# A change to a kernel

A Trainium2 kernel in raw Bass. Each change is traced through the code before it is run; then its result is given, and at the end why.

## The inputs

From the reference program:

~~~python
kernel_name = 'mk_lm_tower_d1_tok_ids1024_r4_e8c4a8'
~~~

The reference program's inputs, by name, type and shape:

~~~text
x: int32 [1, 2048]
L0_tok_weight: float32 [32000, 256]
L0_attn_w_cq: float32 [256, 96]
L0_attn_g_qnorm: float32 [96]
L0_attn_w_dq_nope: float32 [96, 512]
L0_attn_w_dq_rope: float32 [96, 1024]
L0_attn_w_ckv: float32 [256, 32]
L0_attn_g_kvnorm: float32 [32]
L0_attn_w_dk_nope: float32 [32, 512]
L0_attn_w_dv: float32 [32, 512]
L0_attn_w_krope: float32 [256, 64]
L0_attn_w_imp: float32 [256, 1]
L0_attn_w_selk: float32 [256, 1536]
L0_attn_w_selv: float32 [256, 512]
L0_attn_w_wink: float32 [256, 1536]
L0_attn_w_winv: float32 [256, 512]
L0_attn_w_gate: float32 [256, 3]
L0_attn_w_proj: float32 [512, 256]
L0_ffn_router_w: float32 [8, 256]
L0_ffn_w_gate: float32 [8, 512, 256]
L0_ffn_w_up: float32 [8, 512, 256]
L0_ffn_w_down: float32 [8, 256, 512]
~~~

## The kernel

This version passes the check below. Parts that the changes do not touch are left out, as marked.

~~~python
from contextlib import ExitStack
import concourse.bass as bass
from concourse import mybir
F32 = mybir.dt.float32
F32R = mybir.dt.float32r
BF16 = mybir.dt.bfloat16
I32 = mybir.dt.int32
ALU = mybir.AluOpType
ACT = mybir.ActivationFunctionType
AX = mybir.AxisListType
P = 128
T = 2048
# ... lines 13 to 24 left out
CH = 512
NJ = T // CH
WINDOW, SELECT, LATENT = 0, 1, 2
NB = 3
GATE = {LATENT: 0, SELECT: 1, WINDOW: 2}
# ... lines 30 to 42 left out
        self.eng, self.sem, self.base, self.n, self.after = eng, sem, base, 0, after
# ... lines 44 to 60 left out
def embed(nc, g, a, x, weight):
# ... lines 62 to 67 left out
    with ExitStack() as ctx:
# ... lines 69 to 194 left out
            pe.wait_ge(s["scale"], 1)
            nc.tensor.matmul(pt[:, 0:1], g.ones[:], tot[:], start=True, stop=True).then_inc(s["pe"], 1)
        @block.vector
        def _(dve):
            for n in range(NCHUNK):
                dve.wait_ge(ld[n % BUF], 16 * (n // BUF + 1))
                nc.vector.tensor_reduce(part[:, NCHUNK + n:NCHUNK + n + 1], wbuf[:, n % BUF, SPLIT:W], axis=AX.X,
                                        op=ALU.add, apply_absolute_value=True).then_inc(s["dve"], 1)
                if n == NCHUNK - 3:
                    dve.wait_ge(s["wdhi"], 1)
                    nc.vector.tensor_tensor(g.wd_lo[QL:P], wd[QL:P], g.wd_hi[QL:P].bitcast(F32), ALU.subtract).then_inc(s["wdlo"], 1)
            v = Count(dve, s["v"])
            dve.wait_ge(s["act"], NCHUNK)
            dve.wait_ge(s["dve"], NCHUNK)
            nc.vector.tensor_reduce(tot[:], part[:], axis=AX.X, op=ALU.add).then_inc(s["scale"], 1)
            dve.wait_ge(s["pe"], 1)
            v.add(nc.vector.tensor_scalar(scale[:, 0:1], pt[:, 0:1], 1.0 / (VOCAB * C), 1e-5, ALU.mult, ALU.max))
            v.wait()
            v.add(nc.vector.reciprocal(scale[:, 1:2], scale[:, 0:1]))
            v.wait()
            v.add(nc.vector.reciprocal(g.inv[:], scale[:, 1:2]))
            dve.wait_ge(s["gather"], 16 * NT)
            def threshold(j):
                c = slice(4 * j, 4 * j + 4)
                v.add(nc.vector.tensor_scalar(below[:, c, :], rows[:, c, :], scale[:, 1:2], -0.5, ALU.mult, ALU.is_lt))
                v.wait()
                v.add(nc.vector.tensor_scalar(rows[:, c, :], rows[:, c, :], scale[:, 1:2], 0.5, ALU.mult, ALU.is_gt))
                v.wait()
                for t in range(4 * j, 4 * j + 4):
                    nc.vector.scalar_tensor_tensor(rows[:, t, :], rows[:, t, :], 1.0, below[:, t, :], ALU.mult, ALU.subtract,
                                                   accum_out=g.ksum[:, t:t + 1]).then_inc(s["tern"], 1)
            def center(j):
                c = slice(4 * j, 4 * j + 4)
                dve.wait_ge(s["tern"], 4 * j + 4)
                nc.vector.tensor_scalar(mean[:, c], g.ksum[:, c], -1.0 / C, None, ALU.mult).then_inc(s["mean"], 1)
                dve.wait_ge(s["mean"], j + 1)
                for t in range(4 * j, 4 * j + 4):
                    v.add(nc.vector.tensor_scalar(g.U[:, t, :], rows[:, t, :], mean[:, t:t + 1], None, ALU.add))
            threshold(0)
            for j in range(1, NJ):
                threshold(j)
                center(j - 1)
            center(NJ - 1)
            v.wait()
            dve.wait_ge(s["wdlo"], 1)
def merge(*streams):
    out = [((n + 0.5) / len(s), k, t) for k, s in enumerate(streams) for n, t in enumerate(s)]
    return [t for _, _, t in sorted(out, key=lambda x: x[:2])]
EARLY = 6
def front_tasks():
    kw = [("kw", j, part) for j in range(NJ) for part in (1, 2)]
    kr = [("kr", j, n) for j in range(NJ) for n in range(2)]
    values = lambda b: [("v", b, t) for t in range(NT)]
    first = [("kw", j, 0) for j in range(NJ)]
    ranks = [("rank", c, 0) for c in range(NT)]
    second = merge(kw[:4] + [("lt", j, 0) for j in range(NJ)] + kr + kw[4:], values(WINDOW))
    half = len(second) // 2
    second = second[:half] + merge(second[half:], ranks[:EARLY])
    third = merge(ranks[EARLY:] + [None] * 4, [("q", j, part) for j in range(NJ) for part in range(3)] + [None] * 4,
                  [("kn", m, j) for m in range(NG) for j in range(NJ)] + values(LATENT))
    return first + second + [t for t in third if t]
TASKS = front_tasks()
TIMES = [t for t in TASKS if t[0] != "rank"]
TN = {t: n for n, t in enumerate(TIMES)}
RING = 6
READ_BY = {t: "x_act" if t[0] in ("v", "kn") or t[:1] + t[2:] == ("q", 0) else "x_dve" for t in TIMES}
READ_NO = {t: sum(READ_BY[u] == READ_BY[t] for u in TIMES[:n + 1]) for n, t in enumerate(TIMES)}
def products(t):
    kind, _, part = t
    if kind == "kn" or (kind in ("q", "kw") and part == 0):
        return [(t, 0)]
    if kind in ("q", "kw") and part == 2:
        return [(t, 1), (t, 2)]
    return [(t, 0)] if kind == "kr" and part == 1 else []
MADE = [o for t in TASKS for o in products(t)]
MN = {o: n for n, o in enumerate(MADE)}
NO = 3
def maker(o):
    (kind, _, part), r = o
    return "full_act" if kind == "kn" or (kind == "q" and r == 0) else "full_dve" if kind == "kw" and r == 0 else "full_pool"
# ... lines 275 to 280 stand in the diff
        uT = tile("uT", [P, KC, T], F32R)
        lat_hi, lat_lo = tile("lat_hi", [P, T], F32R), tile("lat_lo", [P, T], F32R)
        cos, sin, cos_a, sin_a = g.cos, g.sin, tile("cos_a", [P, T]), tile("sin_a", [P, T])
        row = tile("row_all", [P, T])
        sm = tile("sm", [P, NT, NS])
        ss = tile("lat_ss", [P, 2, NT])
        krot = tile("krot", [P, NT, ROPE])
        var, std, inv2 = tile("var_u", [P, NT]), tile("std_u", [P, NT]), tile("inv2", [P, 1])
        turn_r = tile("turn_row", [NT, 2, P])
        less = tile("less", [P, 2, T], BF16)
        equal = tile("equal", [P, 2, P], BF16)
        turned = tile("turned0", [P, 4, CH])
        full = tile("full0", [P, NO, CH])
        st_hi, st_lo = tile("st_hi0", [P, NO, CH], F32R), tile("st_lo0", [P, NO, CH], F32R)
        values = g.scratch[:].rearrange("p n (h t d) -> p n h t d", h=H, d=DV)
        bank = [ctx.enter_context(nc.psum_tensor(f"b_ps{i}", [P, CH], F32)) for i in range(8)]
        s = {k: nc.alloc_semaphore("b_" + k) for k in
             ("var", "std", "rt", "rstd", "tr", "ut", "turn_r", "turn_c", "row0", "row1", "row0_in", "row1_in", "sm", "smev", "imp", "ca", "rot", "gt",
              "ls", "lrt", "lat", "lhi", "llo", "v", "x", "x_act", "x_dve", "less", "rank", "turn", "full_act", "full_dve", "full_pool",
              "up", "low", "st0", "st1", "st2", "ust", "tst", "lst", "vst0", "vst1", "ranks")}
        block = ctx.enter_context(nc.Block())
        def x_done(eng, t):
            eng.wait_ge(s["x"], TN[t] + 1)
        def turn_done(eng, n):
            if n >= 0:
                last = products(TURNS[n])[-1]
                eng.wait_ge(s["full_pool"], MAKE_NO[last])
        def full_free(eng, n):
            if n >= NO:
                eng.wait_ge(s["low"], n - NO + 1)
        def rows_of(o):
            return ROPE if o[0][0] == "kr" else P
        @block.sync
        def _(sp):
            def row_trip(n):
                sp.wait_ge(s["turn_c"], n + 1)
                sp.dma_start(g.row_dram[n:n + 1, :].rearrange("o (t p) -> (o t) p", p=P), turn_r[:, n, :]).then_inc(s[f"row{n}"], 16)
                sp.wait_ge(s[f"row{n}"], 16)
                if n:
                    sp.wait_ge(s["ca"], 2)
                    sp.wait_ge(s["x_dve"], READ_NO["kw", NJ - 1, 0])
                sp.dma_start(row[:], g.row_dram[n:n + 1, :].to_broadcast([P, T])).then_inc(s[f"row{n}_in"], 16)
            def store(o):
                (kind, i, j), r = o
                n = MN[o]
                sp.wait_ge(s["low"], n + 1)
                for h, half in enumerate((st_hi, st_lo)):
                    if kind == "kn":
                        dst = g.kn_dram[h, i * P:(i + 1) * P, j * CH:(j + 1) * CH]
                    elif kind == "kr":
                        dst = g.kr_dram[h, :, i * CH:(i + 1) * CH]
                    else:
                        dst = (g.q_dram if kind == "q" else g.kw_dram)[h, 0, r, :, i * CH:(i + 1) * CH]
                    sp.dma_start(dst, half[0:rows_of(o), n % NO, :].bitcast(F32)).then_inc(s[f"st{n % NO}"], 16)
            def store_values(b, half):
                sp.wait_ge(s["x_act"], READ_NO["v", b, 8 * half + 7])
                sp.dma_start(g.v_dram[1 if b == WINDOW else 0, :, :, half * 8 * DV:(half + 1) * 8 * DV].rearrange("h p n -> p h n"),
                             values[:, half].rearrange("p h t d -> p h (t d)")).then_inc(s[f"vst{half}"], 16)
            row_trip(0)
            sp.wait_ge(s["ut"], 8)
            for j in range(NJ):
                sp.dma_start(g.ut_dram[j], uT[:, :, j * CH:(j + 1) * CH].bitcast(F32)).then_inc(s["ust"], 16)
            row_trip(1)
            for j in range(NJ):
                for n, tab in enumerate((cos_a, sin_a)):
                    sp.dma_start(g.tab_dram[j, :, n * CH:(n + 1) * CH], tab[:, j * CH:(j + 1) * CH]).then_inc(s["tst"], 16)
            for n, t in enumerate(TASKS):
                if n >= 2:
                    for o in products(TASKS[n - 2]):
                        store(o)
                if t == ("q", 0, 0):
                    sp.wait_ge(s["llo"], NJ)
                    for j in range(NJ):
                        for i, half in enumerate((lat_hi, lat_lo)):
                            sp.dma_start(g.lat_dram[j, :, i * CH:(i + 1) * CH], half[0:QL, j * CH:(j + 1) * CH].bitcast(F32)).then_inc(s["lst"], 16)
                before = TASKS[n - 1]
                if n and before[0] == "v" and before[2] % 8 == 7:
                    store_values(before[1], before[2] // 8)
            for t in TASKS[-2:]:
                for o in products(t):
                    store(o)
            if TASKS[-1][0] == "v":
                store_values(LATENT, 1)
            sp.wait_ge(s["ust"], 16 * NJ)
            sp.wait_ge(s["tst"], 32 * NJ)
            sp.wait_ge(s["lst"], 32 * NJ)
            for n in range(2):
                sp.wait_ge(s[f"vst{n}"], 32)
            for n in range(NO):
                sp.wait_ge(s[f"st{n}"], 32 * len(range(n, len(MADE), NO)))
        @block.gpsimd
        def _(pool):
            pool.wait_ge(s["row0_in"], 16)
            nc.gpsimd.tensor_tensor(sin_a[:], sin[:], row[:], ALU.mult).then_inc(s["ca"], 1)
            nc.gpsimd.tensor_tensor(cos_a[:], cos[:], row[:], ALU.mult).then_inc(s["ca"], 1)
            lowered = 0
            def lower(upto):
                for n in range(lowered, upto):
                    r = rows_of(MADE[n])
                    pool.wait_ge(s["up"], n + 1)
                    nc.gpsimd.tensor_tensor(st_lo[0:r, n % NO, :], full[0:r, n % NO, :], st_hi[0:r, n % NO, :].bitcast(F32), ALU.subtract).then_inc(s["low"], 1)
                return max(lowered, upto)
            made = 0
            behind = [0, 0]
            for t in TASKS:
                lowered = lower(behind.pop(0))
                if t in TURN_NO:
                    pool.wait_ge(s["turn"], TURN_NO[t] + 1)
                    if t[0] == "kr":
                        sums = [(0, 1, ALU.add)]
                    else:
                        sums = [(0, 2, ALU.subtract), (1, 3, ALU.add)]
                    for o, (x, y, op) in zip(products(t), sums):
                        n, r = MN[o], rows_of(o)
                        full_free(pool, n)
                        nc.gpsimd.tensor_tensor(full[0:r, n % NO, :], turned[0:r, x, :], turned[0:r, y, :], op).then_inc(s["full_pool"], 1)
                made += len(products(t))
                behind.append(made)
            lowered = lower(len(MADE))
            pool.wait_ge(s["low"], len(MADE))
        @block.tensor
        def _(pe):
            for n in range(8):
                kc, j = divmod(n, NJ)
                if n >= 4:
                    pe.wait_ge(s["ut"], n - 3)
                for q in range(4):
                    last = nc.tensor.transpose(bank[n % 4][:, q * P:(q + 1) * P],
                                               g.U[:, 4 * j + q, kc * P:(kc + 1) * P].bitcast(F32), g.ident[:])
                last.then_inc(s["tr"], 1)
            pe.wait_ge(s["rstd"], 1)
            nc.tensor.transpose(bank[6][0:NT, 0:P], g.rstd[:], g.ident[:]).then_inc(s["turn_r"], 1)
            pe.wait_ge(s["ut"], 8)
            for t in range(NT):
                if t >= 2:
                    pe.wait_ge(s["smev"], t - 1)
                for kc in range(KC):
                    for w in (g.wsm_hi, g.wsm_lo):
# ... lines 419 to 424 stand in the diff
            pe.wait_ge(s["turn_c"], 2)
            pe.wait_ge(s["smev"], NT)
            for t in range(NT):
# ... lines 428 to 433 stand in the diff
                                            start=(c == 0 and t == 0), stop=False)
                    if t == c:
                        last = nc.tensor.matmul(bank[7][:, t:t + 1], equal[:, c % 2, :], g.ones16[:], start=False, stop=(c == NT - 1))
                last.then_inc(s["rank"], 1)
            def ring_task(t):
# ... lines 439 to 444 stand in the diff
                if kind == "kw":
                    cols = slice(j * P, (j + 1) * P)
                    for kc in range(KC):
                        for w in range(2):
                            last = nc.tensor.matmul(b[:], g.wkw0[:, w, kc, cols], uT[:, kc, i * CH:(i + 1) * CH],
                                                    start=(kc == 0 and w == 0), stop=(kc == KC - 1 and w == 1))
                elif kind == "v" and i == WINDOW:
                    for kc in range(KC):
                        for w in (g.wv_hi, g.wv_lo):
                            last = nc.tensor.matmul(b[:], uT[:, kc, j * P:(j + 1) * P], w[:, kc, :],
                                                    start=(kc == 0 and w is g.wv_hi), stop=(kc == KC - 1 and w is g.wv_lo))
                elif kind == "kr":
                    pe.wait_ge(s["rot"], 2)
                    src = sm[:, :, KR0:KR0 + ROPE] if j == 0 else krot[:]
                    for q in range(4):
                        last = nc.tensor.transpose(b[0:ROPE, q * P:(q + 1) * P], src[:, 4 * i + q, :], g.ident[:])
                elif kind == "lt":
                    pe.wait_ge(s["lat"], 1)
                    for q in range(4):
                        last = nc.tensor.transpose(b[:, q * P:(q + 1) * P], sm[:, 4 * i + q, 0:P], g.ident[:])
                elif kind == "v":
                    pe.wait_ge(s["llo"], NJ)
                    for m, (l, w) in enumerate(((lat_hi, g.wd_hi), (lat_hi, g.wd_lo), (lat_lo, g.wd_hi))):
                        last = nc.tensor.matmul(b[:], l[QL:P, j * P:(j + 1) * P], w[QL:P, 0, :], start=(m == 0), stop=(m == 2))
                elif kind == "kn":
                    pe.wait_ge(s["llo"], NJ)
                    for m, (w, l) in enumerate(((g.wd_hi, lat_hi), (g.wd_hi, lat_lo), (g.wd_lo, lat_hi))):
                        last = nc.tensor.matmul(b[:], w[QL:P, 1, i * P:(i + 1) * P], l[QL:P, j * CH:(j + 1) * CH], start=(m == 0), stop=(m == 2))
                else:
                    pe.wait_ge(s["llo"], NJ)
                    cols = slice(j * P, (j + 1) * P)
                    c = slice(i * CH, (i + 1) * CH)
                    for m, (w, l) in enumerate(((0, lat_hi), (0, lat_lo), (1, lat_hi))):
                        last = nc.tensor.matmul(b[:], g.wq0[:, w, cols], l[0:QL, c], start=(m == 0), stop=(m == 2))
                last.then_inc(s["x"], 1)
            for t in TASKS:
                if t[0] != "rank":
                    ring_task(t)
                elif t[1]:
                    count_ranks(t[1] - 1)
            count_ranks(NT - 1)
        @block.scalar
        def _(act):
            act.wait_ge(s["std"], 1)
            nc.scalar.activation(std[:], var[:], ACT.Sqrt).then_inc(s["rt"], 1)
            for n in range(0, 8, 2):
                kc, j = divmod(n, NJ)
                act.wait_ge(s["tr"], n + 1)
                if n:
                    act.wait_ge(s["ut"], n)
                nc.scalar.copy(uT[:, kc, j * CH:(j + 1) * CH], bank[n % 4][:]).then_inc(s["ut"], 1)
            act.wait_ge(s["rstd"], 1)
            for t in range(NT):
                act.wait_ge(s["sm"], t + 1)
                nc.scalar.activation(sm[:, t, :], bank[4 + t % 2][:, 0:NS], ACT.Copy, scale=g.rstd[:, t:t + 1]).then_inc(s["smev"], 1)
            raised = 0
            def raise_up(upto):
                for n in range(raised, upto):
                    o = MADE[n]
                    r = rows_of(o)
                    if n >= NO:
                        act.wait_ge(s[f"st{n % NO}"], 32 * (n // NO))
                    act.wait_ge(s[maker(o)], MAKE_NO[o])
                    nc.scalar.copy(st_hi[0:r, n % NO, :], full[0:r, n % NO, :]).then_inc(s["up"], 1)
                return max(raised, upto)
            made = 0
            for n, t in enumerate(TASKS):
                kind, i, j = t
                if n == 3:
                    act.wait_ge(s["ls"], 1)
                    nc.scalar.activation(ss[:], ss[:], ACT.Sqrt).then_inc(s["lrt"], 1)
                b = bank[TN[t] % RING] if t in TN else None
                if kind == "v":
                    half = j // 8
                    x_done(act, t)
                    if i == LATENT and j % 8 == 0:
                        act.wait_ge(s[f"vst{half}"], 16)
                    nc.scalar.activation(values[:, half, :, j % 8, :], b[:].rearrange("p (h d) -> p h d", h=H), ACT.Copy,
                                         scale=g.rstd[:, j:j + 1] if i == WINDOW else 1.0).then_inc(s["x_act"], 1)
                elif kind == "lt":
# ... lines 525 to 537 left out
        def _(dve):
# ... lines 539 to 604 left out
            for n, t in enumerate(TASKS):
                kind, i, j = t
# ... lines 607 to 611 left out
                if kind == "rank":
                    compare(i)
                elif kind == "kw" and j == 0:
# ... lines 615 to 621 left out
                elif kind in ("kw", "q") and j:
                    cs, sn = (cos, sin) if kind == "q" else (cos_a, sin_a)
                    x_done(dve, t)
                    if kind == "kw":
                        dve.wait_ge(s["ca"], 2)
                    if j == 1:
                        turn_done(dve, TURN_NO[kind, i, 2] - 1)
# ... lines 629 to 633 left out
                elif kind == "kr":
                    x_done(dve, t)
                    if j == 0:
                        turn_done(dve, TURN_NO[kind, i, 1] - 1)
# ... lines 638 to 641 left out
                elif kind == "lt":
# ... lines 643 to 649 left out
            dve.wait_ge(s["rank"], NT)
            v.add(nc.vector.tensor_copy(g.ranks[:], bank[7][:, 0:NT]))
            v.wait()
def select(nc, g, a):
    with ExitStack() as ctx:
        tile = lambda n, s, d=F32: ctx.enter_context(nc.sbuf_tensor(n, s, d))
        flag = tile("flag", [P, NT])
        run = tile("flag_run", [P, NT])
        zero = tile("zero16", [P, NT])
        pos = tile("pos", [P, NT])
        hot = tile("hot", [P, NT, KEEP], F32R)
        sel_rstd = tile("sel_rstd", [KEEP, 1])
        selT = tile("selT", [P, KC, KEEP])
        wk = tile("wselk", [P, KC, H * DQK])
        wv = tile("wselv", [P, KC, H * DV])
        ktm = tile("ks_tok", [KEEP, H, DQK])
        krt = tile("ks_rot", [KEEP, H, DQK])
        kt1, kt2 = tile("ks_t1", [KEEP, H, HALF]), tile("ks_t2", [KEEP, H, HALF])
        kt3, kt4 = tile("ks_t3", [KEEP, H, HALF]), tile("ks_t4", [KEEP, H, HALF])
        ck, sk = tile("ck", [KEEP, HALF]), tile("sk", [KEEP, HALF])
        khi = tile("ks_hi_all", [QA, H, P], F32R)
        klo = tile("ks_lo_all", [DQK, H, P], F32R)
        gm = tile("gate_tmp", [P, 8])
        vs = tile("v_sel", [P, H, DV])
        part = tile("max_part0", [P, NT, NJ])
        nm = tile("neg_max0", [P, 2 * NT])
        nm_t = tile("neg_max_t0", [2 * NT, P], F32R)
        q_hi, q_lo, kw_hi, kw_lo = (g.head0[0:r, n, :] for n, r in enumerate((QA, DQK, QA, DQK)))
        bank = [ctx.enter_context(nc.psum_tensor(f"s_ps{i}", [P, CH], F32)) for i in range(8)]
        s = {k: nc.alloc_semaphore("s_" + k) for k in
             ("w", "t", "p", "v", "flag", "run", "pos", "hot", "sel", "selc", "selr", "ks", "ks_read", "rope", "kt", "khi", "klo", "vsc", "vone", "st", "ge", "gx", "c1",
              "q", "kw", "low", "m", "m_read", "part", "nm", "turn", "turn_c", "rows", "ones")}
        block = ctx.enter_context(nc.Block())
        maxima = [(t, c) for t in range(NT) for c in range(t // 4 + 1)]
        early, middle = 0, 14
        @block.sync
        def _(sp):
            sp.dma_start(wk[:], a["w_selk"].rearrange("(k p) n -> p k n", p=P)).then_inc(s["w"], 16)
            sp.dma_start(wv[:], a["w_selv"].rearrange("(k p) n -> p k n", p=P)).then_inc(s["w"], 16)
            for n, (half, dram, sem) in enumerate(((q_hi, g.q_dram[0], "q"), (kw_hi, g.kw_dram[0], "kw"), (q_lo, g.q_dram[1], "low"), (kw_lo, g.kw_dram[1], "low"))):
                for r in range(3):
                    row = (0, NOPE, NOPE + HALF)[r]
                    sp.dma_start(half[row:row + NOPE, :].bitcast(F32), dram[0, r, 0:NOPE, :]).then_inc(s[sem], 16)
                if n == 1:
                    sp.dma_start(ck[:], a["cos_tok"]).then_inc(s["t"], 16)
                    sp.dma_start(sk[:], a["sin_tok"]).then_inc(s["t"], 16)
            sp.wait_ge(s["khi"], 4)
            sp.wait_ge(s["c1"], 4)
            sp.dma_start(g.ks_dram[:, 0:QA, :].rearrange("h r k -> r h k"), khi[:].bitcast(F32)).then_inc(s["st"], 16)
            sp.wait_ge(s["klo"], 4)
            sp.dma_start(g.ks_dram[:, QA:QA + DQK, :].rearrange("h r k -> r h k"), klo[:].bitcast(F32)).then_inc(s["st"], 16)
            sp.wait_ge(s["turn_c"], 1)
            for r, b in enumerate((WINDOW, SELECT)):
                sp.dma_start(q_hi[DQK + b:DQK + b + 1, :].bitcast(F32).rearrange("o (t q) -> o t q", q=P),
                             nm_t[r * NT:(r + 1) * NT, :].bitcast(F32)).then_inc(s["rows"], 16)
            sp.wait_ge(s["low"], 96)
            sp.wait_ge(s["rows"], 32)
            sp.wait_ge(s["st"], 32)
        @block.gpsimd
        def _(pool):
            nc.gpsimd.memset(part[:], -3.0e38).then_inc(s["part"], 1)
            nc.gpsimd.memset(zero[:], 0.0).then_inc(s["p"], 1)
            pool.wait_ge(s["part"], 1)
            pool.wait_ge(s["p"], 1)
            c1 = Count(pool, s["c1"])
            c1.add(nc.gpsimd.memset(g.onehot[DQK:QA, :], 0.0))
            c1.wait()
            c1.add(nc.gpsimd.affine_select(out=g.onehot[DQK:QA, :], in_=g.onehot[DQK:QA, :], compare_op=ALU.not_equal, fill=1.0,
                                           base=0, pattern=[[-1, NB]], channel_multiplier=1))
            c1.wait()
            c1.add(nc.gpsimd.tensor_copy(khi[DQK:QA, :, :].rearrange("r h k -> r (h k)"),
                                         g.onehot[DQK:QA, SELECT:SELECT + 1].to_broadcast([NB, H * P])))
            c1.wait()
            nc.gpsimd.memset(g.v_one[:].bitcast(F32), 1.0).then_inc(s["vone"], 1)
            pool.wait_ge(s["vone"], 1)
            c1.add(nc.gpsimd.tensor_copy(kw_hi[DQK:QA, :], g.onehot[DQK:QA, WINDOW:WINDOW + 1].to_broadcast([NB, T])))
            c1.wait()
        @block.tensor
        def _(pe):
            done = 0
# ... lines 730 to 735 stand in the diff
                        pe.wait_ge(s["q"], 48)
                        pe.wait_ge(s["kw"], 48)
                    w = min(CH, (t + 1) * P - c * CH)
                    diag = c == t // 4
                    ins = nc.tensor.matmul(b[:, 0:w], q_hi[0:DQK, t * P:(t + 1) * P], kw_hi[0:DQK, c * CH:c * CH + w], start=True, stop=not diag)
                    if diag:
                        ins = nc.tensor.matmul(b[:, w - P:w], g.ident16[:], g.mask_qk[:], start=False, stop=True)
# ... lines 743 to 753 stand in the diff
                    last = nc.tensor.matmul(bank[1 + kc][:, 0:KEEP], g.U[:, t, kc * P:(kc + 1) * P], hot[:, t, :], start=(t == 0), stop=(t == NT - 1))
            last.then_inc(s["sel"], 1)
# ... lines 756 to 761 stand in the diff
                for kc in range(KC):
                    w = wk[:, kc, n * CH:(n + 1) * CH] if n < 3 else wv[:, kc, :]
# ... lines 764 to 769 stand in the diff
            last.then_inc(s["kt"], 1)
            done = max_products(done, len(maxima))
            pe.wait_ge(s["khi"], 1)
            for n in range(2):
                pe.wait_ge(s["ks_read"], 3)
                for r in range(8):
                    last = nc.tensor.matmul(bank[3 + n][:, r * KEEP:(r + 1) * KEEP], q_hi[0:DQK, (8 * n + r) * P:(8 * n + r + 1) * P],
                                            khi[0:DQK, 0, 0:KEEP], start=True, stop=True)
                last.then_inc(s["m"], 1)
            pe.wait_ge(s["nm"], 1)
            nc.tensor.transpose(bank[5][0:2 * NT, 0:P], nm[:], g.ident[:]).then_inc(s["turn"], 1)
        @block.scalar
        def _(act):
            act.wait_ge(s["ge"], 1)
            nc.scalar.activation(gm[:, 2:5], g.gates[:], ACT.Exp, bias=gm[:, 0:1], accum_out=gm[:, 1:2]).then_inc(s["gx"], 1)
            act.wait_ge(s["ks"], 4)
            act.wait_ge(s["selr"], 1)
            for r in range(0, P, KEEP):
                nc.scalar.activation(vs[r:r + KEEP], bank[2][0:KEEP, :].rearrange("p (h d) -> p h d", h=H), ACT.Copy, scale=sel_rstd[:, 0:1]).then_inc(s["vsc"], 1)
            act.wait_ge(s["vsc"], 2)
            act.wait_ge(s["vone"], 1)
            nc.scalar.copy(g.v_one[:, :, DV:2 * DV], vs[:]).then_inc(s["vone"], 1)
            act.wait_ge(s["kt"], 1)
            for n in range(2):
                for r in range(0, P, KEEP):
                    nc.scalar.copy(khi[0:DQK, 8 * n:8 * n + 8, r:r + KEEP], bank[n][0:DQK, :].rearrange("p (h k) -> p h k", h=8)).then_inc(s["khi"], 1)
        @block.vector
        def _(dve):
            v = Count(dve, s["v"])
            done = 0
            def maxima_of(n, last):
                for t, c in maxima[n:last]:
                    dve.wait_ge(s["m"], n + 1)
                    if n == 0:
                        dve.wait_ge(s["part"], 1)
                    w = min(CH, (t + 1) * P - c * CH)
                    nc.vector.tensor_reduce(part[:, t, c:c + 1], bank[6 + n % 2][:, 0:w], axis=AX.X, op=ALU.max).then_inc(s["m_read"], 1)
                    n += 1
                return n
            nc.vector.tensor_scalar(flag[:], g.ranks[:], float(KEEP), None, ALU.is_lt).then_inc(s["flag"], 1)
            dve.wait_ge(s["flag"], 1)
            dve.wait_ge(s["p"], 1)
            v.add(nc.vector.tensor_tensor_scan(run[:], flag[:], zero[:], 0.0, ALU.add, ALU.add))
            v.wait()
            nc.vector.tensor_tensor(run[:], run[:], flag[:], ALU.subtract).then_inc(s["run"], 1)
            v.add(nc.vector.tensor_reduce(gm[:, 0:1], g.gates[:], axis=AX.X, op=ALU.max))
            v.wait()
            nc.vector.tensor_scalar(gm[:, 0:1], gm[:, 0:1], -1.0, None, ALU.mult).then_inc(s["ge"], 1)
            dve.wait_ge(s["pos"], 1)
            v.add(nc.vector.tensor_copy(pos[:], bank[0][:, 0:NT]))
            v.wait()
            for t in range(NT):
                nc.vector.tensor_scalar(hot[:, t, :], g.slots[:], pos[:, t:t + 1], flag[:, t:t + 1], ALU.is_equal, ALU.mult).then_inc(s["hot"], 1)
            done = maxima_of(done, early)
            dve.wait_ge(s["gx"], 1)
            v.add(nc.vector.reciprocal(gm[:, 5:6], gm[:, 1:2]))
            v.wait()
            v.add(nc.vector.tensor_scalar(g.gates[:], gm[:, 2:5], gm[:, 5:6], None, ALU.mult))
            dve.wait_ge(s["sel"], 1)
            v.add(nc.vector.tensor_copy(selT[:, 0, :], bank[1][:, 0:KEEP]))
            nc.vector.tensor_copy(selT[:, 1, :], bank[2][:, 0:KEEP]).then_inc(s["selc"], 1)
            dve.wait_ge(s["sel"], 2)
            nc.vector.tensor_copy(sel_rstd[:], bank[0][0:KEEP, NT:NT + 1]).then_inc(s["selr"], 1)
            v.wait()
            dve.wait_ge(s["selr"], 1)
            for n in range(4):
                if n < 3:
                    dve.wait_ge(s["ks"], n + 1)
                    nc.vector.tensor_scalar(ktm[:].rearrange("p h d -> p (h d)")[:, n * CH:(n + 1) * CH], bank[3 + n][0:KEEP, :], sel_rstd[:, 0:1], None,
                                            ALU.mult).then_inc(s["ks_read"], 1)
                done = maxima_of(done, early + (n + 1) * (middle - early) // 4)
            dve.wait_ge(s["ks_read"], 3)
            dve.wait_ge(s["t"], 32)
            x1, x2 = ktm[:, :, NOPE:NOPE + HALF], ktm[:, :, NOPE + HALF:DQK]
            cb = ck[:].unsqueeze(1).to_broadcast([KEEP, H, HALF])
            sbc = sk[:].unsqueeze(1).to_broadcast([KEEP, H, HALF])
            v.add(nc.vector.tensor_tensor(kt1[:], x1, cb, ALU.mult))
            v.add(nc.vector.tensor_tensor(kt2[:], x2, sbc, ALU.mult))
            v.add(nc.vector.tensor_tensor(kt3[:], x1, sbc, ALU.mult))
            v.add(nc.vector.tensor_tensor(kt4[:], x2, cb, ALU.mult))
# ... lines 850 to 881 left out
def units():
    w = [row(WINDOW, j) for j in range(NJ)]
# ... lines 884 to 891 left out
ORDER = (WINDOW, LATENT, SELECT)
LAST_UNIT = {b: max(i for i, u in enumerate(UNITS) if u[0] == b) for b in ORDER}
def outputs():
    first, last = {}, {}
    for i, (b, j, k) in enumerate(UNITS):
        first.setdefault((b, j), i)
# ... lines 898 to 902 left out
    bank, before = {}, {}
    for o in sorted(first, key=first.get):
        n = min(owner, key=lambda k: ends(owner[k]))
        assert ends(owner[n]) < first[o]
        bank[o], before[o] = n, owner[n]
# ... lines 908 to 918 left out
def schedule():
# ... lines 920 to 923 left out
    for h in range(H):
# ... lines 925 to 932 left out
        if h + 1 < H:
            spread(h, max_tasks(h + 1, SELECT, None) + max_tasks(h + 1, WINDOW, range(NJ)), HU - 3, NU - 8)
# ... lines 935 to 959 left out
def attend(nc, g, a):
    with ExitStack() as ctx:
# ... lines 962 to 969 left out
        vals = {b: tile(n, [P, NT, P], F32R) for b, n in ((WINDOW, "v_win"), (LATENT, "v_lat"))}
# ... lines 971 to 993 left out
        k_hi = {LATENT: [k1_hi] * 2, WINDOW: kw_hi, SELECT: ks_hi}
        k_lo = {LATENT: [k1_lo] * 2, WINDOW: [kw_lo] * 2, SELECT: ks_lo}
# ... lines 996 to 1019 left out
        def low_slot(b):
            return 0 if b == WINDOW else 1
        def low_stored(eng, b, h):
            if b == LATENT or h:
                prev = (SELECT, h) if b == LATENT else (WINDOW if b == WINDOW else LATENT, h - 1)
                low_count(eng, *prev)
                eng.wait_ge(s["o_read"], read_count(prev[0], NJ - 1, prev[1]))
        def low_count(eng, b, h):
            if b == WINDOW:
# ... lines 1029 to 1047 left out
        def _(sp):
# ... lines 1049 to 1060 left out
            def load_kw(h, n):
                back_h = (2, 1)[n]
                if h >= back_h:
                    wait_unit(sp, "scores", h - back_h, LAST_UNIT[WINDOW])
# ... lines 1065 to 1111 left out
            def store_rows(h, n):
                sp.wait_ge(s["nmax_t"], NEG[("neg", h, n)] + 1)
                for r, b in enumerate((LATENT,) if n == 0 else (WINDOW, SELECT)):
# ... lines 1115 to 1121 left out
            def sums_stored(h):
                low_count(sp, WINDOW, h)
# ... lines 1124 to 1140 left out
            load_v(0, WINDOW)
# ... lines 1142 to 1150 left out
            for h in range(H):
# ... lines 1152 to 1192 left out
                if nxt:
                    load_kw(h + 1, 1)
                    load_v(h + 1, WINDOW)
# ... lines 1196 to 1237 left out
        def split_number(h, b):
            return 2 * h + (1 if b == WINDOW else 2)
        @block.gpsimd
        def _(pool):
# ... lines 1242 to 1246 left out
            for c in (0, 3 * DV):
                nc.gpsimd.memset(vals[WINDOW][:, :, c:c + DV].bitcast(F32), 1.0).then_inc(s["set"], 1)
# ... lines 1249 to 1278 left out
        def _(act):
            def split_up(h, b):
                act.wait_ge(s["v_w" if b == WINDOW else "v_l"], 16 * (h + 1))
# ... lines 1282 to 1290 left out
            split_up(0, WINDOW)
            for h in range(H):
                for i in range(NU):
                    if i == SPLIT_L:
                        split_up(h, LATENT)
                    if i == SPLIT_W and h + 1 < H:
                        split_up(h + 1, WINDOW)
# ... lines 1298 to 1329 left out
        def pe_task(pe, t):
# ... lines 1331 to 1334 left out
            if t[0] == "max":
                _, h, b, q, c = t
                par = h % 2
                if t == _MX[h, b]:
                    pe.wait_ge(s["q"], 96 * h)
                    name = {SELECT: "ks", WINDOW: "kw", LATENT: "k1"}[b]
                    pe.wait_ge(s[name], 48 * h if b == WINDOW else 32 * (h + 1))
# ... lines 1342 to 1388 left out
        def pe_values(pe, h, i):
            b, j, k = UNITS[i]
            if j == 0 and k == 0 and b != SELECT:
                pe.wait_ge(s["v_low_w" if b == WINDOW else "v_low_l"], h + 1)
                if h == 0:
                    pe.wait_ge(s["set"], 3 if b == WINDOW else 5)
# ... lines 1395 to 1516 left out
        def _(dve):
            def split_low(h):
                raw, up = vals[WINDOW][:, :, 2 * DV:3 * DV], vals[WINDOW][:, :, DV:2 * DV]
                dve.wait_ge(s["v_up"], split_number(h, WINDOW))
# ... lines 1521 to 1524 left out
            for half, b in ((k1_hi, LATENT), (kw_hi[1], WINDOW)):
# ... lines 1526 to 1593 left out
        both, incl, excl = (tile("r_" + n, [P, E, NT]) for n in ("both", "incl", "excl"))
# ... lines 1595 to 1607 left out
        bank = [ctx.enter_context(nc.psum_tensor(f"m_ps{i}", [P, CH], F32)) for i in range(8)]
# ... lines 1609 to 1878 left out
            nc.vector.tensor_tensor(both[:], em(hot[:, 0]), em(hot[:, 1]), ALU.add).then_inc(s["both"], 1)
# ... lines 1880 to 2116 left out
def layer(nc, a, out):
# ... lines 2118 to 2123 left out
    g.kn_dram, g.kr_dram = scratch("kn", 2, H * NOPE, T), scratch("kr", 2, ROPE, T)
# ... lines 2125 to 2128 left out
    with ExitStack() as ctx:
# ... lines 2130 to 2133 left out
        g.before = tile("before", [P, CH], BF16)
        with ExitStack() as mid:
            with ExitStack() as front:
# ... lines 2137 to 2145 left out
                g.U = tile("U", [P, NT, C], F32R)
# ... lines 2147 to 2191 left out
def kernel(**inputs):
# ... lines 2193 to 2199 left out
    for name, value in {**given, **rope_tables(), **head_layout(inputs["L0_attn_w_dq_nope"], inputs["L0_attn_w_dq_rope"], inputs["L0_attn_w_wink"]),
# ... lines 2201 to 2203 left out
        args[name] = nc.dram_tensor(f"in_{name}_dram", v.shape, _mybir.dt.from_np(v.dtype), kind="ExternalInput").ap()
    outs = [nc.dram_tensor(f"out_{i}_dram", shape, _mybir.dt.from_np(_np.dtype(dtype)), kind="ExternalOutput").ap()
# ... lines 2206 to 2210 left out
~~~

## The check

Each version is built for the chip and then run in the instruction-level simulator with its race detector on. The run must end, and the outputs must be finite and agree with the reference within bounds. A version can fail by a data race, a semaphore race, a deadlock, NaN or inf, wrong values, a read of memory that it has not written, or a refusal by the build. The simulator fills memory that was never written with NaN and refuses most reads of bytes that still belong to an earlier tile. The race detector takes semaphore waits and drains, with what follows from them, as order. Queue order serves between TensorE's matmuls and transposes, except in the row-tile case below; on another engine it does not order a compute instruction's write after an earlier compute instruction's read, whatever the distance. It also counts as data races, when nothing orders them, two engines on one PSUM bank and 32-partition quadrant, reads included; two matmuls from different row tiles of one tiling mode into one bank and quadrant; and two Pool instructions in which different Q7 cores both read or both write the same 16 partitions, the cores being counted from each operand's start partition. A wait on an engine's compute instruction covers its earlier compute instructions. Most reads of SBUF or PSUM bytes last written under another tensor's name are refused, padding included.

## Change 1, to the kernel above

~~~diff
--- before.py
+++ after.py
@@ -275,6 +275,9 @@
 MAKE_NO = {o: sum(maker(u) == maker(o) for u in MADE[:n + 1]) for n, o in enumerate(MADE)}
 TURNS = [t for t in TASKS if t[0] == "kr" and t[2] == 1 or t[0] in ("q", "kw") and t[2] == 2]
 TURN_NO = {t: n for n, t in enumerate(TURNS)}
+def idle_products(nc, g, bank, n):
+    for _ in range(n):
+        nc.tensor.matmul(bank[:, CH // 2:CH], g.U[:, 0, 0:P], g.U[:, 0, :], start=False, stop=True, skip_group_check=True)
 def project(nc, g, a):
     with ExitStack() as ctx:
         tile = lambda n, s, d=F32: ctx.enter_context(nc.sbuf_tensor(n, s, d))
@@ -419,6 +422,7 @@
                         last = nc.tensor.matmul(bank[4 + t % 2][:, 0:NS], uT[:, kc, t * P:(t + 1) * P], w[:, kc, :],
                                                 start=(kc == 0 and w is g.wsm_hi), stop=(kc == KC - 1 and w is g.wsm_lo))
                 last.then_inc(s["sm"], 1)
+            idle_products(nc, g, bank[6], 8)
             pe.wait_ge(s["imp"], 1)
             pe.wait_ge(s["turn_c"], 1)
             nc.tensor.transpose(bank[6][0:NT, P:2 * P], g.imp[:], g.ident[:]).then_inc(s["turn_r"], 1)
@@ -428,6 +432,7 @@
                 last = nc.tensor.matmul(bank[6][:, 0:3], g.ones[:], sm[:, t, GATE0:GATE0 + 3], start=(t == 0), stop=(t == NT - 1))
             last.then_inc(s["gt"], 1)
             def count_ranks(c):
+                idle_products(nc, g, bank[6], 8)
                 pe.wait_ge(s["less"], c + 1)
                 for t in range(NT):
                     last = nc.tensor.matmul(bank[7][:, t:t + 1], less[:, c % 2, t * P:(t + 1) * P], g.ones16[:],
@@ -439,6 +444,8 @@
                 kind, i, j = t
                 n = TN[t]
                 b = bank[n % RING]
+                if kind in ("q", "kn") or (kind == "v" and i == WINDOW):
+                    idle_products(nc, g, bank[6], 4)
                 if n >= RING:
                     old = TIMES[n - RING]
                     pe.wait_ge(s[READ_BY[old]], READ_NO[old])
@@ -730,6 +737,8 @@
             def max_products(n, last):
                 for t, c in maxima[n:last]:
                     b = bank[6 + n % 2]
+                    if n >= middle:
+                        idle_products(nc, g, bank[2], 3)
                     if n >= 2:
                         pe.wait_ge(s["m_read"], n - 1)
                     if n == 0:
@@ -743,11 +752,14 @@
                     ins.then_inc(s["m"], 1)
                     n += 1
                 return n
+            idle_products(nc, g, bank[7], 24)
             pe.wait_ge(s["flag"], 1)
             nc.tensor.matmul(bank[0][:, 0:NT], g.strict[:], flag[:], start=True, stop=False)
+            idle_products(nc, g, bank[7], 4)
             pe.wait_ge(s["run"], 1)
             nc.tensor.matmul(bank[0][:, 0:NT], g.ones[:], run[:], start=False, stop=True).then_inc(s["pos"], 1)
             done = max_products(done, early)
+            idle_products(nc, g, bank[7], 8)
             for t in range(NT):
                 pe.wait_ge(s["hot"], t + 1)
                 for kc in range(KC):
@@ -756,6 +768,7 @@
             for t in range(NT):
                 last = nc.tensor.matmul(bank[0][0:KEEP, NT:NT + 1], hot[:, t, :].bitcast(F32), g.rstd[:, t:t + 1], start=(t == 0), stop=(t == NT - 1))
             last.then_inc(s["sel"], 1)
+            idle_products(nc, g, bank[7], 4)
             pe.wait_ge(s["w"], 32)
             pe.wait_ge(s["selc"], 1)
             for n in range(4):
@@ -764,6 +777,7 @@
                     last = nc.tensor.matmul(bank[(3, 4, 5, 2)[n]][0:KEEP, :], selT[:, kc, :], w, start=(kc == 0), stop=(kc == KC - 1))
                 last.then_inc(s["ks"], 1)
                 done = max_products(done, early + (n + 1) * (middle - early) // 4)
+            idle_products(nc, g, bank[0], 32)
             pe.wait_ge(s["rope"], 1)
             for h in range(H):
                 last = nc.tensor.transpose(bank[h // 8][0:DQK, (h % 8) * KEEP:(h % 8 + 1) * KEEP], krt[:, h, :], g.ident[0:KEEP, 0:KEEP])
~~~

### Trace

1. The hunks in order.
 - The new helper `idle_products(nc, g, bank, n)` issues n TensorE matmuls into columns 256:512 of a bank, on all 128 partitions. It reads `g.U[:, 0, ...]`, uses `start=False`, and carries no wait and no increment.
 - In `project`, 8 products into `bank[6]` stand after the `sm` loop and before `pe.wait_ge(s["turn_c"], 1)`.
 - In `count_ranks`, 8 products into `bank[6]` stand before the `less` wait.
 - In `ring_task`, 4 products into `bank[6]` stand before the ring wait for q, kn and WINDOW v tasks.
 - In `select.max_products`, 3 products into `bank[2]` are issued for n >= 14.
 - In `select`, 24, 4, 8 and 4 products go to `bank[7]`, and 32 go to `bank[0]` before the `rope` wait.

2. Is the helper's matmul legal? `g.U` is `[P, NT, C]` F32R. The transposes pass n = 0..7 as `divmod(n, NJ)` with NJ = 4, so KC is 2 and C is 256. The stationary operand is [128,128], the moving one [128,256] and the output `CH // 2:CH` = 256 fp32 columns, 1 KiB inside one bank. Both inputs are F32R in SBUF. U is written by `center` in `embed`, before `project`. The operands and shape are legal.

3. Can `start=False` spoil values by itself? Per the Trainium skill's PSUM page, a matmul without `first_mm` adds or overwrites per element according to the bits and clears nothing. Columns 256:512 of `b_ps6` carry no printed data: the uses are 0:P, P:2P and 0:3. A `start=False` product into column 300, say, leaves the group in columns 0:3 alone. Values in `bank[6]` survive. Simultaneous access there remains to be checked, since the check counts two engines on one bank and quadrant, reads included.

4. First `bank[6]` burst. `nc.tensor.transpose(bank[6][0:NT, 0:P], g.rstd[:], g.ident[:]).then_inc(s["turn_r"], 1)` writes quadrant 0. Some engine reads it into `turn_r` and increments `turn_c`. That reader is not in the printed ACT code before the `sm` copies, and Pool cannot reach PSUM, so it is in the left-out DVE lines. Between the transpose and the burst PE waits on `ut` >= 8 and `smev` up to 14. `smev` belongs to ACT. `ut` could cover the read only if DVE placed it before its last uT copy, which is not printed. The wait naming this read, `turn_c` >= 1, now stands after the burst. This one is likely a race, but its DVE order is unseen.

5. Gate sums. PE runs 16 matmuls `bank[6][:, 0:3]`, then `last.then_inc(s["gt"], 1)`. Whoever reads the sums must wait for `gt` >= 1, so the read starts after that increment. What does PE wait for before its next `bank[6]` write? That depends on the task order.

6. Running `front_tasks`: `first` gives kw tasks at n = 0..3. In `second`, the first stream has 4 + 4 + 8 + 4 = 20 entries and the WINDOW values 16. The merge keys are 0.5/20 = 0.025 for kw and 0.5/16 = 0.031 for v. So n = 4 is `("kw", 0, 1)` and n = 5 is `("v", WINDOW, 0)`; neither is a rank task.

7. Ring tasks 0 to 4 are kw. `if n >= RING` with RING = 6 is false, and the kw branch has no wait. At n = 5, `kind == "v" and i == WINDOW` holds, so 4 products into `bank[6]` are issued, again with n < 6. From the `gt` increment to these writes PE has no wait at all. The reader of `bank[6][:, 0:3]`, 128 partitions, therefore has nothing that puts it before them. Writes in columns 256:512 touch the same bank and all four quadrants. The reading line is left out, but `g.gates` feeds the printed `tensor_reduce` with `ALU.max` in `select`, and `gt` exists to announce these sums. That makes a PSUM bank conflict likely, unless left-out lines order the read after these writes.

8. `count_ranks` and later `ring_task` bursts: `bank[6]` has no further printed reader, so beyond the gate read they add nothing new. Ranks accumulate in `bank[7]`, a different bank.

9. `select`, `bank[7]`: the bursts of 24, 4, 8 and 4 all stand before `max_products` first uses `bank[6 + n % 2]` with n = 1, because `early` is 0. No printed engine reads `s_ps7` in that stretch. The max products open with `start=True`. No conflict arises there.

10. `select`, `bank[0]`, 32 products: the earlier readers are the `pos` copy and `sel_rstd` from `bank[0][0:KEEP, NT:NT + 1]`. The first precedes every `hot` increment, and PE waits `hot` up to 16. For the second, `max_products` up to n = 13 waits `m_read` >= 12. DVE issues those reduces after the `selr` copy, and a wait on an engine's compute instruction covers its earlier compute instructions. The later transposes overwrite their columns. The order is closed by `pe.wait_ge(s["m_read"], n - 1)`.

11. `select`, `bank[2]`, n >= 14: the fourth projection, n = 3 of `(3, 4, 5, 2)[n]`, writes `bank[2][0:KEEP, :]`, all 512 columns, and raises `ks` to 4. ACT reads it in `nc.scalar.activation(vs[r:r + KEEP], bank[2][0:KEEP, :]...)` with increments of `vsc`. PE then waits `rope`, does the transposes with `kt`, and enters `max_products(done, len(maxima))`. At n = 14 three products go into `bank[2][:, 256:512]` after no wait on ACT. `pe.wait_ge(s["khi"], 1)`, which would cover the `vsc` reads, comes after the whole call. `m_read` and `rope` are DVE's; the printed DVE waits `gx`, which precedes the `vs` reads on ACT. A `vsc` wait in left-out lines 850 to 881 cannot be excluded, but none is printed for DVE or PE.

12. Would the `bank[2]` case be a value fault instead? Columns 256:512 of the projection have their bits set, so a product landing before ACT's read adds U-products into `v_sel`. ACT usually has time, since the 32 idle products and the rope work lie between, so an unordered access is the surer description.

13. Deadlock: the helper adds neither waits nor increments, so no semaphore count moves. Space is unchanged too.

14. Weighing: a `bank[6]` conflict at the gate sums looks likely from the printed PE lines and would be met in `project`, with the `turn_c` burst possibly even sooner. The `bank[2]` write against ACT's read is a second case of the same kind. The forecast is that the race detector reports unordered accesses to one PSUM bank.

Verdict before the run: it fails with a data race (chance of passing: 4 in 100).

### Result

The version failed with a data race.

~~~text
PsumBankConflict: PSUM bank conflict (core 0): PE WRITE(b_ps6) and the earlier DVE READ(b_ps6) both use PSUM bank 6, partitions 0-31, and nothing orders them: the earlier instruction is DVE instruction #77 and engine PE is only synchronized with DVE instructions through #76.
Prior Instruction I-2350 : DVE TensorCopy wait:S[b_turn_r]>=1 out=[dt.float32@turn_row_set:[[256, 16], [1, 128]]] in=[dt.float32@b_ps6_set:[[512, 16], [1, 128]]]  update:S[b_turn_c]++1
Current Instruction I-923 :  PE Matmult out=[dt.float32@b_ps6_set+256:[[512, 128], [1, 256]]] in=[dt.float32r@U_set:[[4096, 128], [1, 256]], dt.float32r@U_set:[[4096, 128], [1, 128]]] start_tensor_calc=False stop_tensor_calc=True tile_size=(128, 128) tile_position=(0, 0) 
~~~

## Trying a fix

Step 4 found this: the message's PE Matmult I-923 writes b_ps6+256 while DVE TensorCopy I-2350, instruction #77, reads bank 6; PE knows DVE only through #76. Steps 5 to 7 suspect the same slip, and step 11 names it. Project's bursts need an unread bank, bank[2]'s the vsc wait.

~~~diff
--- before.py
+++ after.py
@@ -276,7 +276,7 @@
 TURNS = [t for t in TASKS if t[0] == "kr" and t[2] == 1 or t[0] in ("q", "kw") and t[2] == 2]
 TURN_NO = {t: n for n, t in enumerate(TURNS)}
-def idle_products(nc, g, bank, n):
-    for _ in range(n):
-        nc.tensor.matmul(bank[:, CH // 2:CH], g.U[:, 0, 0:P], g.U[:, 0, :], start=False, stop=True, skip_group_check=True)
+def idle_products(nc, g, bank, n, start=False, stop=True):
+    for m in range(n):
+        nc.tensor.matmul(bank[:, CH // 2:CH], g.U[:, 0, 0:P], g.U[:, 0, :], start=(start and m == 0), stop=stop, skip_group_check=True)
 def project(nc, g, a):
     with ExitStack() as ctx:
@@ -423,5 +423,5 @@
                                                 start=(kc == 0 and w is g.wsm_hi), stop=(kc == KC - 1 and w is g.wsm_lo))
                 last.then_inc(s["sm"], 1)
-            idle_products(nc, g, bank[6], 8)
+            idle_products(nc, g, bank[7], 8, start=True)
             pe.wait_ge(s["imp"], 1)
             pe.wait_ge(s["turn_c"], 1)
@@ -433,5 +433,5 @@
             last.then_inc(s["gt"], 1)
             def count_ranks(c):
-                idle_products(nc, g, bank[6], 8)
+                idle_products(nc, g, bank[7], 8, stop=False)
                 pe.wait_ge(s["less"], c + 1)
                 for t in range(NT):
@@ -446,5 +446,5 @@
                 b = bank[n % RING]
                 if kind in ("q", "kn") or (kind == "v" and i == WINDOW):
-                    idle_products(nc, g, bank[6], 4)
+                    idle_products(nc, g, bank[7], 4, stop=False)
                 if n >= RING:
                     old = TIMES[n - RING]
@@ -753,5 +753,5 @@
                     n += 1
                 return n
-            idle_products(nc, g, bank[7], 24)
+            idle_products(nc, g, bank[7], 24, start=True)
             pe.wait_ge(s["flag"], 1)
             nc.tensor.matmul(bank[0][:, 0:NT], g.strict[:], flag[:], start=True, stop=False)
@@ -783,4 +783,5 @@
                 last = nc.tensor.transpose(bank[h // 8][0:DQK, (h % 8) * KEEP:(h % 8 + 1) * KEEP], krt[:, h, :], g.ident[0:KEEP, 0:KEEP])
             last.then_inc(s["kt"], 1)
+            pe.wait_ge(s["vsc"], 2)
             done = max_products(done, len(maxima))
             pe.wait_ge(s["khi"], 1)
~~~

In project, bank[7] has no printed reader until rank reaches NT, after every burst. Columns 256:512 miss the rank columns. The opening start=True products run with no group open and keep select from adding onto b_ps7 bytes. The vsc wait adds no cycle, since ACT's vs copies need only work that precedes kt. The main risk is the group check inside the rank accumulation, or an unseen bank[7] reader. Chance of passing: 82 in 100.

The patched version passed the check.

The pass confirms that the bursts in `bank[7]` and the `vsc` wait leave no reported conflict; the patched version was not run on a chip. It cures the fault and keeps every burst. PE may no longer start the final max products before ACT's `vs` copies end. No run tested the `vsc` wait or the new `start` and `stop` arguments alone. As far as the reported pair goes, the first burst could instead stay in `bank[6]`, behind the `turn_c` wait; that was not run.

## Why change 1 failed

The rule is in the check's text: two engines on one bank and 32-partition quadrant, reads included, are a data race when nothing orders them. The message shows that the columns do not matter. In the passing kernel the `turn_c` wait stood before PE's next write to that bank; the change puts the first burst's writes before that wait.

A run on a chip can go wrong when the accesses coincide: the Trainium skill's PSUM page measures error 1004 and wrong reads for a TensorE write against a VectorE read. That overlap was not run here.

The trace in hindsight. Step 4 decided it, and called the race likely because the DVE lines were left out. The message settles that doubt: the reader is on DVE, and the waits before the burst do not cover it. Step 14 leaned first on the gate-sum case and put the reported one as "possibly even sooner". Steps 5 to 7 recount PE's side correctly, but their reader is left out and the failing run stopped before that pair; the patched version moves those products to `bank[7]`. Step 11's `bank[2]` case was also not reached, and the step took `rope` to be DVE's from unseen lines; the patched version puts a `vsc` wait before it.

To carry over. When filler matmuls are added to a PSUM bank, find every other engine's access to that bank and quadrant, read or write, whatever its columns. Check that waits order each one against the filler: for an earlier access, the wait that covers it must stand before the filler, not after it.
